# A change to a kernel

A Trainium2 kernel in Tile. Each change is traced through the code before it is run; then its result is given, and at the end why.

## The inputs

From the reference program:

~~~python
kernel_name = 'mk_flamingo_gated_d2_seqx_r4_af06a6'
~~~

The reference program's inputs, by name, type and shape:

~~~text
x: float32 [2, 1024, 256]
ctx_2048: float32 [2, 77, 512]
mask_BxS2_if0: int32 [2, 77]
g_xattn: float32 [2]
g_ffn: float32 [2]
L0_xattn_W_in: float32 [256, 256]
L0_xattn_b_in: float32 [256]
L0_xattn_g_res: float32 [256]
L0_xattn_g_init: float32 [512]
L0_ffn_Wr: float32 [256, 8]
L0_ffn_br: float32 [8]
L0_ffn_W1: float32 [8, 256, 1024]
L0_ffn_b1: float32 [8, 1024]
L0_ffn_W2: float32 [8, 1024, 256]
L0_ffn_b2: float32 [8, 256]
L1_xattn_w_qkv: float32 [768, 256]
L1_xattn_w_proj: float32 [256, 256]
L1_xattn_b_proj: float32 [256]
L1_ffn_gate_w: float32 [32, 256]
L1_ffn_w1: float32 [32, 256, 192]
L1_ffn_w3: float32 [32, 256, 192]
L1_ffn_w2: float32 [32, 192, 256]
L1_ffn_e_bias: float32 [32]
~~~

## The kernel

This version passes the check below. Parts that the changes do not touch are left out, as marked.

~~~python
import math
from contextlib import ExitStack, nullcontext
import numpy as np
import concourse.bacc as bacc
import concourse.bass as bass
import concourse.tile as tile
from concourse import bass_utils, mybir
from concourse.bass import ds
F32 = mybir.dt.float32
F16 = mybir.dt.float16
BF16 = mybir.dt.bfloat16
I32 = mybir.dt.int32
AF = mybir.ActivationFunctionType
ALU = mybir.AluOpType
AX = mybir.AxisListType
PSUM = bass.MemoryType.PSUM
DRAM = bass.MemoryType.DRAM
P = 128
D = 256
S = 1024
# ... lines 21 to 30 left out
XA = 2
G0 = 4
LO0 = tuple(range(16))
STEPS = ((0,0),(0,1),(3,0),(3,1),(3,2),(3,3),(3,4),(3,5))
STAGE = (1, 2, 3, 4, 5, 6, 7, None)
# ... lines 36 to 43 stand in the diff
    for m in least:
        new = best + m
        for t in range(m + 1, cap // P + 1):
            c = (t - 1) * P + 1
            new[c:] = np.maximum(new[c:], best[:tokens + 1 - c] + t)
# ... lines 49 to 51 left out
FIXED0 = [(e, w) for e, n in enumerate(LEAST0) for w in range(n)]
# ... lines 53 to 58 left out
BIG = float(1 << 18)
EPS = 1e-5
NH, HD = 16, 16
NKT = S // P + 1
VW = 17
CLIM = 800.0
# ... lines 65 to 71 stand in the diff
C_H0 = C_E + 32
C_H1 = C_H0 + 4
C_N = C_H1 + 4
Q_WIN, Q_GR, Q_BIN, Q_GI, Q_BR, Q_G4, Q_EB, Q_BP, Q_WR, Q_GW, Q_B1, Q_N = (
    0, 512, 514, 770, 1026, 1034, 1038, 1070, 1326, 1342, 1406, 1470)
def make_consts():
# ... lines 78 to 84 stand in the diff
    dt = -math.log(-math.expm1(logp))
    a = math.exp(-dt)
    b = math.exp(logp)
    q = np.arange(NC2)
    d = q[None, :] - q[:, None]
    with np.errstate(over="ignore", under="ignore"):
        c[:NC2, C_LMT:C_LMT + NC2] = np.where(d >= 0, b * a ** np.maximum(d, 0).astype(np.float64), 0.0)
# ... lines 92 to 94 left out
    for at, e, least, n in ((C_H0, E0, LEAST0, 3), (C_H1, E1, LEAST1, 2)):
# ... lines 96 to 100 left out
def drain(g):
    for _ in g:
        pass
class Chain:
    def __init__(self, gens):
        self.gens = list(gens)
    def add(self, g):
        self.gens.append(g)
    def step(self):
        while self.gens:
            try:
                next(self.gens[0])
                return True
            except StopIteration:
                self.gens.pop(0)
        return False
    def rest(self):
        while self.step():
            pass
class Prog:
    def __init__(self, nc, tc, io, stop=None):
        self.nc, self.tc, self.io, self.stop = nc, tc, io, stop
        self.gather = None
    def rsqrt(self, pool, v, n):
        nc = self.nc
        y = pool.tile([P, n], F32, tag="nr_y", name="nr_y")
        t = pool.tile([P, n], I32, tag="nr_t", name="nr_t")
        a = pool.tile([P, n], F32, tag="nr_a", name="nr_a")
        nc.vector.tensor_scalar(t[:], v.bitcast(I32), 1, None, ALU.logical_shift_right)
        nc.vector.tensor_scalar(y[:].bitcast(I32), t[:], -1.0, float(0x5F3759DF), ALU.mult, ALU.add)
        for _ in range(3):
# ... lines 132 to 135 left out
    def stats(self, pool, xs, mul, add, bufs=None):
        nc = self.nc
        n = len(xs)
        mv = pool.tile([P, n, 2], F32, tag=f"ln_mv{bufs}", name="ln_mv", bufs=bufs)
        v = pool.tile([P, n], F32, tag="ln_v", name="ln_v")
        for i, x in enumerate(xs):
            st = pool.tile([P, 6], F32, tag="ln_st", name="ln_st")
            nc.vector.bn_stats(st[:], x)
            nc.vector.bn_aggr(mv[:, i, :], st[:])
        nc.vector.tensor_scalar(v[:], mv[:, :, 1], mul, add, ALU.mult, ALU.add)
        return mv, self.rsqrt(pool, v[:], n)
    def scale_of(self, pool, tot, n):
        nc = self.nc
        t = pool.tile([P, n], I32, tag="sc_t", name="sc_t")
        u = pool.tile([P, 2, n], I32, tag="sc_u", name="sc_u")
        sv = pool.tile([P, 2, n], I32, tag="sc_s", name="sc_s")
        f = pool.tile([P, n], F32, tag="sc_f", name="sc_f")
        nc.vector.tensor_copy(f[:], tot)
        nc.vector.tensor_scalar(t[:], f[:].bitcast(I32), 23, None, ALU.logical_shift_right)
        nc.vector.tensor_scalar(t[:], t[:], 1.0, None, ALU.add)
        nc.vector.tensor_scalar(t[:], t[:], 1, None, ALU.logical_shift_right)
# ... lines 157 to 160 left out
    def split3(self, pool, dst, src, shape, r=None):
# ... lines 162 to 165 left out
        nc.vector.tensor_tensor(r, src, dst[0], ALU.subtract)
        nc.vector.tensor_copy(dst[1], r)
        nc.vector.tensor_tensor(dst[2], r, dst[1], ALU.subtract)
    def setup(self, cp):
# ... lines 170 to 172 left out
        cst = cp.tile([P, C_N], F32, name="cst")
        par = cp.tile([P, Q_N], F32, name="par")
        self.cst, self.par = cst, par
        self.mi = cp.tile([NC2, 2], I32, name="mi")
        nc.sync.dma_start(self.mi[:], io["mask"])
        nc.sync.dma_start(cst[:], io["cst"])
# ... lines 179 to 181 left out
        self.ident = cst[:, C_ID:C_ID + P]
        self.ones = cst[:, C_ONE:C_ONE + P]
        self.lti = cst[:, C_LTI:C_LTI + P]
        self.pcol = cst[:, C_P:C_P + 1]
        idh = cp.tile([P, P], F16, name="idh")
# ... lines 187 to 193 stand in the diff
        nc.vector.tensor_copy(self.idb[:], self.ident)
        tg = cp.tile([P, 4], F32, name="tg")
        self.tg = tg
    def depool_common(self, cp, wp, pp, big):
        nc, cst, par = self.nc, self.cst, self.par
# ... lines 199 to 205 left out
        pb = pp.tile([NC2, 512], F32, tag="pm", name="pb", bufs=1)
        nc.tensor.matmul(pb[:, 0:2], self.lti[:NC2, :NC2], mf[:], start=True, stop=True)
# ... lines 208 to 210 left out
        nc.vector.tensor_scalar(ng[:], bi[:], 0.0, float(S), ALU.is_lt, ALU.mult)
# ... lines 212 to 216 left out
        bt = big[1][:NC2, 3072:3584].bitcast(F32)
        nc.vector.tensor_scalar(bt, par[:NC2, Q_BIN:Q_BIN + D], tg0[:NC2], None, ALU.mult)
# ... lines 219 to 226 left out
        nc.vector.tensor_scalar(ss[:], ss[:], 1.0 / 512, EPS, ALU.mult, ALU.add)
        r = self.rsqrt(wp, ss[:], 2)
        self.oh, self.dep = [], []
        return dict(cx=cx, bi=bi, io_t=io_t, p1=p1, bt=bt, r=r, big=big[1], r3=big[0][:NC2, 3072:3584].bitcast(F32))
    def depool(self, b, C, cp, wp, pp):
        nc, cst, par = self.nc, self.cst, self.par
# ... lines 233 to 235 left out
        bm = C["big"][:NC2, S:3 * S].bitcast(F32)
        for h in range(2):
            pc = pp.tile([NC2, 512], F32, tag="pth", name="pc", bufs=2)
            nc.tensor.matmul(pc[:], self.on16[:NC2, :NC2], hit[:, 512 * h:512 * h + 512], start=True, stop=True)
            nc.scalar.activation(bm[:, 512 * h:512 * h + 512], pc[:], AF.Sign)
        nc.vector.tensor_tensor_scan(bm, bm, bm, 0.0, ALU.add, ALU.bypass)
        nc.vector.tensor_scalar(bm, bm, 1.0, float(NC2), ALU.max, ALU.min)
        oh = cp.tile([NC2, S], BF16, name=f"oh{b}")
        nc.vector.tensor_scalar(oh[:], bm, C["p1"][:], None, ALU.is_equal)
        self.oh.append(oh)
# ... lines 246 to 248 left out
        pd = pp.tile([NC2, 512], F32, tag="pm", name="pd", bufs=1)
        nc.tensor.matmul(pd[:, :D], cst[:NC2, C_LMT:C_LMT + NC2], hp, start=True, stop=True)
        nc.vector.scalar_tensor_tensor(hp, pd[:, :D], tg0[:NC2], C["bt"], ALU.mult, ALU.add)
        dep = cp.tile([NC2, 3, D], BF16, name=f"dep{b}")
        self.split3(wp, [dep[:, q, :] for q in range(3)], hp, [NC2, D], C["r3"])
        self.dep.append(dep)
    def shift_scale(self, pool, mv, r, n, tag):
        nb = pool.tile([P, n], F32, tag=tag, name=tag, bufs=4)
        self.nc.vector.scalar_tensor_tensor(nb[:], mv[:, :, 0], -1.0, r, ALU.mult, ALU.mult)
        return nb
    def layer0_stats(self, tiles, wp):
        nc = self.nc
        mv, r = self.stats(wp, [self.x[:, i, :] for i in tiles], 1.0 + EPS, EPS * EPS, 4)
# ... lines 262 to 268 left out
        pt = pp.tile([P, 2, P], F32, tag="pt", name="pt", bufs=2)
# ... lines 270 to 273 left out
        py = pp.tile([P, D], F32, tag="py", name="py")
# ... lines 275 to 280 left out
    def router(self, g, R, wp, pp):
        nc, tc = self.nc, self.tc
        E, K = R["E"], R["K"]
        G = R["G"]
        tiles = list(range(G * g, G * g + G))
        mv, r = self.stats(wp, [self.x[:, i, :] for i in tiles], 1.0, EPS)
# ... lines 287 to 337 left out
        w = R["wp"].tile([P, G, E], F32, tag="w", name="w", bufs=NT // G if R["kind"] == "softmax" else 2)
# ... lines 339 to 374 left out
        wk = wp.tile([P, G, 3, K], F32, tag="wk", name="wk")
# ... lines 376 to 426 left out
    def prefill(self, R, zt, e=None):
# ... lines 428 to 441 left out
    def tables(self, R, cp, wp, pp):
        nc, cst = self.nc, self.cst
# ... lines 444 to 499 left out
        sp = wp.tile([P, NS], F32, tag="t_sp", name="t_sp")
# ... lines 501 to 555 left out
    def w0_prep(self, es, W, pp, tag="pw", bufs=1, after=None):
# ... lines 557 to 569 left out
        pt = pp.tile([P, m], F32, tag=tag, name="pt_w2", bufs=bufs)
# ... lines 571 to 604 left out
        self.gather = nc.gpsimd.indirect_dma_start(out=xg[:], out_offset=None, in_=R["xd"][:],
                                     in_offset=bass.IndirectOffsetOnAxis(ap=it[:, 0:1], axis=0))
# ... lines 607 to 621 left out
        pt = pp.tile([P, 4, P], F16, tag="pt", name="pt", bufs=1)
# ... lines 623 to 626 left out
        return dict(xg=xg, w1=w1, xt=xt, r=rs, fixed=fixed)
# ... lines 628 to 654 left out
        c.update(hh=hh, hl=hl, sc=sc, ix=ix)
# ... lines 656 to 661 left out
        py = pp.tile([P, 2, D], F32, tag="py", name="py", bufs=2)
# ... lines 663 to 673 left out
    def y_out(self, j, R, ix, y):
# ... lines 675 to 682 left out
        R["ysc"].append(b)
    def y_early(self, R, b, mine, other):
        if other in R["kinds"]:
            self.tc.declare_no_dep(b.ins, group=R["name"] + other, reason="the first batch's rows are in the first slots")
        self.tc.add_to_no_dep_group(R["name"] + mine, b.ins)
        R["kinds"].add(mine)
        if mine == "early":
            data = mybir.DependencyInfo(mybir.DependencyClass.Sync, mybir.DependencyReason.DATA)
            self.tc.add_manual_dep(b.ins, R["ysc"][R["first"] - 1].ins.name, data)
    def qkv_weights(self, A, cp, sp, pp, tag):
        nc, io = self.nc, self.io
        def stage(name):
            return sp.tile([P, 2048], F32, tag="wst", name=name)
# ... lines 696 to 701 left out
        yield
# ... lines 703 to 706 left out
        nc.vector.tensor_reduce(cn.rearrange("p h b -> p b h"), cs.rearrange("p b (h d) -> p b h d", h=NH), AX.X, ALU.add)
        cm = cx[:, 1568:1584]
        nc.vector.tensor_reduce(cm, cn, AX.X, ALU.max)
        pt = pp.tile([P, 512], F32, tag=tag, name="ct", bufs=1)
        nc.tensor.transpose(pt[:NH, 0:P], cm, self.ident)
        ch = cx[:NH, 1584:1585]
        nc.vector.tensor_reduce(ch, pt[:NH, 0:P], AX.X, ALU.max)
        dg = cx[:NH, 1600:1616]
        nc.vector.tensor_scalar(dg, self.ident[:NH, :NH], ch, None, ALU.mult)
        pt = pp.tile([P, 512], F32, tag=tag, name="cb", bufs=1)
        nc.tensor.matmul(pt[:, 0:NH], self.ones[:NH], dg, start=True, stop=True)
        nc.vector.tensor_copy(A["kb"][:], pt[:, 0:NH])
        yield
# ... lines 720 to 724 left out
        for k in range(2):
            nc.scalar.activation(sq, tv[:, k], AF.Square, accum_out=ss[:, k:k + 1])
            nc.vector.tensor_reduce(hs[:, k, :], sq[:, D:2 * D].rearrange("p (h d) -> p h d", h=NH), AX.X, ALU.add)
        yield
        pt = pp.tile([P, 512], F32, tag=tag, name="pt_q", bufs=1)
        for k in range(2):
            nc.tensor.matmul(pt[:, 0:1], self.ones, ss[:, k:k + 1], start=(k == 0), stop=(k == 1))
        for k in range(2):
            nc.tensor.matmul(pt[:, NH:2 * NH], self.ones, hs[:, k, :], start=(k == 0), stop=(k == 1))
        s, si = self.scale_of(cp, pt[:, 0:1], 1)
        A["inv"] = si
        nc.vector.scalar_tensor_tensor(A["kb"][:], pt[:, NH:2 * NH], 258.0, A["kb"][:], ALU.mult, ALU.max)
        yield
        for k in range(2):
            nc.scalar.activation(w16[:, k, 0, :], tv[:, k], AF.Identity, scale=s)
            nc.vector.scalar_tensor_tensor(w16[:, k, 1, :], tv[:, k], s, w16[:, k, 0, :], ALU.mult, ALU.subtract)
        nc.sync.dma_start(A["wqd"][:], w[:, 0:6 * D].bitcast(F16))
        yield
    def attn_weights(self, A, cp, tp):
        nc, io = self.nc, self.io
        A["w"] = cp.tile([P, 2, 2, 3 * D], F16, name="wqkv16")
        nc.sync.dma_start(A["w"][:].rearrange("p k s n -> p (k s n)"), A["wqd"][:])
        wpj = tp.tile([P, 2, D], F32, name="wproj", bufs=1)
        nc.sync.dma_start(wpj[:], io["w_projT"].rearrange("(k p) n -> p k n", p=P))
# ... lines 749 to 755 stand in the diff
        nc.sync.dma_start(cx[:NC2], self.io["ctx"].rearrange("b p d -> p b d"))
        A["cx"] = cx
        for b in range(2):
            V = cp.tile([P, NKT * NH * VW + 16], F32, name=f"vaug{b}")
            nc.gpsimd.memset(V[:, (NKT - 1) * NH * VW:], 0.0)
            Vv = V[:, 0:NKT * NH * VW].rearrange("p (t h d) -> p t h d", t=NKT, h=NH)
            if b:
                nc.gpsimd.memset(Vv[:, 0:NKT - 1, :, HD:VW], 1.0)
            else:
                nc.sync.dma_start(V[:, 0:(NKT - 1) * NH * VW], A["vd"][:])
# ... lines 766 to 772 stand in the diff
        kt = cp.tile([P, NKT, 4, KW], BF16, name="ksp")
        nc.gpsimd.memset(kt[:, NKT - 1], 0.0)
        nc.gpsimd.memset(kt[:, 0:NKT - 1, :, 96:KR], 1.0)
        nc.gpsimd.memset(kt[:NC2, NKT - 1, :, 96:KR], 1.0)
        A["qsp"], A["ksp"] = qt, kt
    def attn_qkv(self, b, j, mv, r, A, wp, pp, tags, bufs, xp=None):
        nc = self.nc
        x = self.x[:, 8 * b + j, :]
        m = j % mv.shape[1]
        xn = wp.tile([P, D], F32, tag="xna", name="xna", bufs=bufs)
        nc.vector.tensor_scalar(xn[:], x, mv[:, m, 0:1], r[:, m:m + 1], ALU.subtract, ALU.mult)
        xh = wp.tile([P, 2 * D], F16, tag="xha", name="xha", bufs=bufs)
        nc.vector.tensor_copy(xh[:, 0:D], xn[:])
        nc.vector.tensor_tensor(xh[:, D:2 * D], xn[:], xh[:, 0:D], ALU.subtract)
        yield
        pt = pp.tile([P, 4, P], F16, tag=tags[4], name="pt_a", bufs=tags[5])
# ... lines 789 to 792 left out
        yield
# ... lines 794 to 801 left out
        yield
# ... lines 803 to 807 left out
        qe = wp.tile([P, 512], F32, tag="qe", name="qe", bufs=bufs)
        if b:
            vo = A["V"][b][1][:, j, :, 0:HD]
        else:
            vt = wp.tile([P, NH, VW], F32, tag="vt", name="vt", bufs=bufs)
            nc.gpsimd.memset(vt[:, :, HD:VW], 1.0)
            vo = vt[:, :, 0:HD]
        vi = pv[:].rearrange("p (h d) -> p h d", h=NH)
        if b:
            nc.vector.tensor_scalar(qe[:], pq[:], inv, None, ALU.mult)
            nc.vector.tensor_scalar(vo, vi, inv, None, ALU.mult)
        else:
            nc.scalar.activation(qe[:], pq[:], AF.Identity, scale=inv)
            nc.scalar.activation(vo, vi, AF.Identity, scale=inv)
            nc.sync.dma_start(A["vd"][:, j * NH * VW:(j + 1) * NH * VW], vt[:].rearrange("p h d -> p (h d)"))
        sq = wp.tile([P, D], F32, tag="sqa", name="sqa", bufs=1)
        nc.gpsimd.tensor_tensor(sq[:], qe[:, 0:D], qe[:, 0:D], ALU.mult)
        nc.vector.tensor_reduce(A["qn"][b][:, j, :], sq[:].rearrange("p (h d) -> p h d", h=NH), AX.X, ALU.add)
        for s in range(2):
            nc.sync.dma_start(A["qkd"][b].rearrange("g p t s c -> p t s g c")[:, j, s],
                              qe[:, D * s:D * s + D].rearrange("p (g c) -> p g c", g=4))
# ... lines 829 to 851 stand in the diff
        if side == 0:
            sp, dst = A["qsp"], A["qT"][b, hg]
        else:
# ... lines 855 to 863 stand in the diff
            rc = wp.tile([P, 1, 4, HD], F32, tag="src", name="src", bufs=1)
            cs = A["cx"][:NC2, b:b + 1, 64 * hg:64 * hg + 64].rearrange("p t (h d) -> p t h d", h=4)
            parts.append((sp[:NC2, 8:9], cs, rc[:NC2]))
        for v, x, rr in parts:
            nc.vector.tensor_copy(v[:, :, :, 0:16], x)
            nc.vector.tensor_tensor(rr, x, v[:, :, :, 0:16], ALU.subtract)
            nc.vector.tensor_copy(v[:, :, :, 16:32], rr)
            if side == 0:
                nc.vector.tensor_tensor(v[:, :, :, 32:48], rr, v[:, :, :, 16:32], ALU.subtract)
# ... lines 873 to 875 left out
            else:
                nc.vector.tensor_tensor(v[:, :, :, 48:64], rr, v[:, :, :, 16:32], ALU.subtract)
# ... lines 878 to 880 left out
        yield
        if side == 0:
            c = A["cneg"][b][:, :, 4 * hg:4 * hg + 4]
            r1 = wp.tile([P, 8, 4], F32, tag="s3c", name="s3c")
            nc.vector.tensor_copy(sp[:, :, :, 96], c)
            nc.vector.tensor_tensor(r1[:], c, sp[:, :, :, 96], ALU.subtract)
            nc.vector.tensor_copy(sp[:, :, :, 97], r1[:])
            nc.vector.tensor_tensor(sp[:, :, :, 98], r1[:], sp[:, :, :, 97], ALU.subtract)
        for t0 in range(0, n, 2):
            m = min(2, n - t0)
            pt = pp.tile([KR, 2, 4, P], BF16, tag="pa", name="pt_h")
            for t in range(m):
                for h in range(4):
                    nc.tensor.transpose(pt[:, t, h, :], sp[:, t0 + t, h, 0:KR], self.idb[:])
            d = dst[:, :, P * t0:P * (t0 + m)].rearrange("p h (t c) -> p t h c", t=m)
            (nc.scalar.copy if act and (t0 // 2) % 2 else nc.vector.tensor_copy)(d, pt[:, 0:m])
            yield
    def attn_tiles(self, b, hg, side, A, ap):
        if side == 0:
            A["qT"][b, hg] = ap.tile([KR, 4, S], BF16, tag="qT", name="qT", bufs=2)
        else:
            A["kT"][b, hg] = ap.tile([KR, 4, NKT * P], BF16, tag="kT", name="kT", bufs=2)
    def attn_max(self, b, A, ap, wp, pp):
        nc = self.nc
        for side in range(2):
            self.attn_tiles(b, 0, side, A, ap)
        for hg in range(4):
# ... lines 908 to 913 stand in the diff
            for t in range(8):
                mx = wp.tile([P, 4, 2], F32, tag="mx", name="mx")
                pc = pp.tile([P, 4, NC2], F32, tag="pm", name="pc_m", bufs=1)
                for h in range(4):
                    q = qT[0:96, h, P * t:P * t + P]
                    ps = pp.tile([P, 2, 512], F32, tag="ps", name="ps_m")
                    for c in range(2):
                        nc.tensor.matmul(ps[:, c, :], q, kT[0:96, h, 512 * c:512 * c + 512], start=True, stop=True)
                    nc.vector.tensor_reduce(mx[:, h, 0:1], ps[:].rearrange("p a b -> p (a b)"), AX.X, ALU.max)
                    nc.tensor.matmul(pc[:, h, :], q, kT[0:96, h, S:S + NC2], start=True, stop=True)
                nc.vector.tensor_reduce(mx[:, :, 1], pc[:], AX.X, ALU.max)
                m = wp.tile([P, 4], F32, tag="mneg", name="mneg")
                nc.vector.tensor_tensor(m[:], mx[:, :, 0], mx[:, :, 1], ALU.max)
                nc.vector.tensor_scalar(A["cneg"][b][:, t, 4 * hg:4 * hg + 4], m[:], -1.0, None, ALU.mult)
    def attn_heads(self, b, hg, qb, A, wp, pp):
        nc = self.nc
        qT, kT, V = A["qT"][b, hg], A["kT"][b, hg], A["V"][b][0]
# ... lines 931 to 933 left out
        for kt in range(NKT + 1):
            cur = []
            if kt < NKT:
                for pr in range(2):
                    ps = pp.tile([P, 2, 512], F32, tag="ps", name="ps")
                    for u in range(2):
                        h = 2 * pr + u
                        nc.tensor.matmul(ps[:, u, :], kT[:, h, P * kt:P * kt + P], qT[:, h, q0:q0 + 512],
                                         start=True, stop=True)
                    pe = wp.tile([P, 2, 512], F32, tag="pexp", name="pexp", bufs=4)
                    nc.scalar.activation(pe[:], ps[:], AF.Exp)
                    cur.append(pe)
            if prev is not None:
                for u in range(4):
                    v = VW * (NH * (kt - 1) + 4 * hg + u)
                    nc.tensor.matmul(acc[32 * u:32 * u + 32, :], V[:, v:v + 32], prev[u // 2][:, u % 2, :],
                                     start=(kt == 1), stop=(kt == NKT))
            prev = cur
            yield
        ot = wp.tile([P, 512], F32, tag="ot", name="ot")
        nc.vector.tensor_copy(ot[:], acc[:])
        pt = pp.tile([P, 4, 4, 32], F32, tag="pa", name="pt_o")
        for t in range(4):
            nc.tensor.transpose(pt[:, t].rearrange("p h d -> p (h d)"), ot[:, P * t:P * t + P], self.ident)
# ... lines 958 to 960 left out
        nc.vector.tensor_tensor(o[:].rearrange("p t (g h d) -> p t g h d", g=4, h=4)[:, :, hg], pt[:, :, :, 0:HD],
                                rc[:, :, :, None].to_broadcast([P, 4, 4, HD]), ALU.mult)
    def attn_out(self, b, qb, t, A, wp, pp):
# ... lines 964 to 966 left out
        pt = pp.tile([P, 2, P], F32, tag="pa", name="pt_p")
        for k in range(2):
            nc.tensor.transpose(pt[:, k, :], o[:, t, P * k:P * k + P], self.ident)
        oT = wp.tile([P, 2, P], F32, tag="oT", name="oT", bufs=2)
        nc.vector.tensor_copy(oT[:], pt[:])
        py = pp.tile([P, D], F32, tag="pm", name="py_p", bufs=self.R1["tags"][3])
        for k in range(2):
            nc.tensor.matmul(py[:], oT[:, k, :], A["wpj"][:, k, :], start=(k == 0), stop=(k == 1))
        nc.vector.tensor_tensor(x, x, py[:], ALU.add)
        yield
    def attention(self, R0, dp, W1, route, after):
        nc, tc = self.nc, self.tc
        with ExitStack() as so:
            tp = so.enter_context(tc.tile_pool(name="att", bufs=2, side="right", reuse_waits="tile"))
            late = []
            def finish(b, qb, A, pp):
                for t in range(4):
                    yield from self.attn_out(b, qb, t, A, tp, pp)
                if route:
                    yield from route(2 * b + qb, tp, pp)
            with ExitStack() as st:
                pp = st.enter_context(tc.tile_pool(name="atp", bufs=2, space=PSUM, reuse_waits="tile"))
                self.attn_main(st, R0, dp, W1, tp, pp, finish, late)
            after()
            with tc.tile_pool(name="ltp", bufs=4, space=PSUM, reuse_waits="tile") as pp:
                self.R1["tags"] = ("pa", "pm", 4, 4)
                for a in late:
                    drain(finish(*a, pp))
    def attn_main(self, st, R0, dp, W1, tp, pp, finish, late):
        nc, tc = self.nc, self.tc
        ap = st.enter_context(tc.tile_pool(name="at", bufs=1, reuse_waits="tile"))
# ... lines 998 to 1005 stand in the diff
            for j in range(8):
                yield from self.attn_qkv(b, j, mv, r, A, wp, pp, ("pa", "pm", 2, 1, "pa", 2), 2)
                self.add_bp(8 * b + j, A)
        for i in range(8):
            self.add_bp(i, A)
        def split(b, hg, side, act=False):
            self.attn_tiles(b, hg, side, A, ap)
            yield from self.attn_split(b, hg, side, A, wp, pp, act)
# ... lines 1014 to 1028 stand in the diff
                A["o"][b, qb] = (tp if b else wp).tile([P, 4, D], F32, tag="otok", name="otok", bufs=2)
            for hg, qb in ORDER[b]:
                nxt = {(0, 0): (b, 1), (1, 0): (b, 2), (2, 0): (b, 3), (3, 0): (1, 0) if b == 0 else None}.get((hg, qb))
                if nxt == (1, 0):
                    bg.rest()
                    bound(1)
                if nxt:
                    first = Chain([split(*nxt, 1), split(*nxt, 0)])
                for _ in self.attn_heads(b, hg, qb, A, wp, pp):
                    first.step()
                    if (b, hg, qb) == (1, 2, 0):
# ... lines 1040 to 1042 left out
                if qb == 1 or (b, hg, qb) == (1, 2, 0):
                    first.rest()
                A["left"][b, qb] -= 1
                if A["left"][b, qb] == 0:
                    if (b, qb) == (1, 1):
                        late.append((b, qb, A))
# ... lines 1049 to 1052 left out
    def w1_tables(self, W):
# ... lines 1054 to 1056 left out
        def twice(v):
            return v[:, None, :].to_broadcast([P, 2, E1])
# ... lines 1059 to 1062 left out
    def w1_prep(self, e, W, sp, pp):
        nc, io = self.nc, self.io
        wf = sp.tile([P, 2, 2, I1], F32, tag="v_wf", name="v_wf")
        for n, src in enumerate(("w1", "w3")):
            nc.sync.dma_start(wf[:, :, n, :], io[src][e].rearrange("(k p) i -> p k i", p=P))
        w2 = sp.tile([P, 2, D], F32, tag="v_w2", name="v_w2")
# ... lines 1069 to 1071 left out
        yield
        ss = sp.tile([P, 2], F32, tag="v_ss", name="v_ss")
        for n, v in enumerate((wf[:].rearrange("p k n i -> p (k n i)"), w2[:].rearrange("p k d -> p (k d)"))):
            j = sp.tile([P, 768], BF16, tag="v_j", name="v_j", bufs=1)[:, 0:768 - 256 * n]
            nc.vector.scalar_tensor_tensor(j, v, 1.0, v, ALU.mult, ALU.mult, accum_out=ss[:, n:n + 1])
        yield
        pt = pp.tile([P, 2], F32, tag="pa", name="pt_v")
        nc.tensor.matmul(pt[:], self.ones, ss[:], start=True, stop=True)
        tx = sp.tile([P, 2], I32, tag="v_tx", name="v_tx")
        nc.vector.tensor_scalar(tx[:], pt[:].bitcast(I32), 2.0 ** 23, None, ALU.add)
        nc.vector.tensor_scalar(tx[:], tx[:], 24, None, ALU.logical_shift_right)
        sc = W["sc"][:, :, :, e]
        nc.vector.tensor_scalar(sc[:, 0].bitcast(I32), tx[:], -2.0 ** 23, 201.0 * 2 ** 23, ALU.mult, ALU.add)
        nc.vector.tensor_scalar(sc[:, 1].bitcast(I32), tx[:], 2.0 ** 23, 53.0 * 2 ** 23, ALU.mult, ALU.add)
        yield
        wo = sp.tile([P, W1N], F16, tag="v_wo", name="v_wo", bufs=1)
# ... lines 1088 to 1093 left out
        yield
# ... lines 1095 to 1100 left out
        nc, R = self.nc, self.R1
# ... lines 1102 to 1113 left out
        return dict(xg=xg)
# ... lines 1115 to 1117 left out
        pt = pp.tile([P, 4, P], F16, tag="pt", name="pt", bufs=2)
# ... lines 1119 to 1148 left out
        c.update(a=a, sc=sc, ix=ix)
# ... lines 1150 to 1152 left out
        pt = pp.tile([P, 2, 2, P], F16, tag="pa", name="pt_a", bufs=2)
# ... lines 1154 to 1156 left out
        at = wp.tile([P, 2, 2, P], F16, tag="aT", name="aT")
# ... lines 1158 to 1162 left out
        at, r = c["at"], c["r"] + 8 * I1
        wv = W["w"][:, 0:ne, :].rearrange("p e c -> p (e c)")
        py = pp.tile([P, D], F32, tag="py", name="py", bufs=2)
# ... lines 1166 to 1174 left out
    def moe1_weights(self, W):
        nc = self.nc
        mp = W["st"].enter_context(self.tc.tile_pool(name="m1", bufs=1, reuse_waits="tile"))
# ... lines 1178 to 1182 left out
    def moe1(self, R, W):
        nc, tc = self.nc, self.tc
        with ExitStack() as st:
            mp = st.enter_context(tc.tile_pool(name="m1t", bufs=1, side="right", reuse_waits="tile"))
            pp = st.enter_context(tc.tile_pool(name="m1p", bufs=2, space=PSUM, reuse_waits="tile"))
            R["tags"] = ("pt", "py", 2, 2)
            with ExitStack() as s2:
                tp = s2.enter_context(tc.tile_pool(name="tabv", bufs=1, side="right", reuse_waits="tile"))
                R["vals"] = W["vals"] = [tp.tile([P, 2, E1], F32, name=f"v1_{n}") for n in range(3)]
                self.w1_tables(W)
                self.tables(R, mp, s2.enter_context(tc.tile_pool(name="tab1", bufs=1, side="right", reuse_waits="tile")), pp)
            wp = st.enter_context(tc.tile_pool(name="m1w", bufs=2, side="right", reuse_waits="tile"))
            st.enter_context(tc.manual_schedule(engines={mybir.EngineType.SP}))
            def slots(j0, j1):
                ctx = {}
                for t in range(j0, j1 + 5):
# ... lines 1199 to 1208 left out
                    if j0 <= t - 5 < j1:
                        self.slot1_down(t - 5, ctx.pop(t - 5), R, W, wp, pp)
            slots(0, MAIN1)
            self.more(R, MORE1, slots)
        W["st"].close()
        with ExitStack() as st:
            wp = st.enter_context(tc.tile_pool(name="c1w", bufs=NT, reuse_waits="tile"))
            yv = R["y"][0:T * K1, :].rearrange("(i p k) d -> p i k d", p=P, k=K1)
            ov = self.io["out"].rearrange("b (i p) d -> p (b i) d", p=P)
            for i in range(NT):
                yt = wp.tile([P, K1, D], F32, tag="yt", name="yt")
                nc.sync.dma_start(yt[:], yv[:, i])
                nc.vector.tensor_tensor(yt[:, 0:2, :], yt[:, 0:2, :], yt[:, 2:4, :], ALU.add)
                nc.gpsimd.tensor_tensor(yt[:, 0, :], yt[:, 0, :], yt[:, 1, :], ALU.add)
                nc.vector.tensor_tensor(yt[:, 0, :], self.x[:, i, :], yt[:, 0, :], ALU.add)
                nc.scalar.dma_start(ov[:, i, :], yt[:, 0, :])
    def run(self):
        nc, tc, io = self.nc, self.tc, self.io
        with ExitStack() as top:
            cp = top.enter_context(tc.tile_pool(name="cp", bufs=1, reuse_waits="tile"))
            dp = top.enter_context(tc.tile_pool(name="dp", bufs=1, space=DRAM))
            self.setup(cp)
            R1 = dict(name="r1", G=4, E=E1, K=K1, least=LEAST1, passes=C_H1, n=2, first=FIRST1, kinds=set(), NS=NS1, kind="sigmoid", gate=self.tg[:, 3:4], wmul=W1N, npay=7, nxn=2, one=1, act=False, lo=(),
                      tags=("pa", "pm", 2, 1), sc=[], ysc=[], w=[], bias=self.par[:, Q_EB:Q_EB + E1])
            R1["xd"] = dp.tile([(E1 + 1) * REG, row_words(K1)], I32, name="xd1")
            R1["y"] = dp.tile([T * K1 + NS1 * P, D], F32, name="y1")
            self.R1 = R1
# ... lines 1236 to 1244 stand in the diff
                    drain(self.combine0(range(8, NT), R0, wp, "yt", 3))
                self.dump()
                return
            R1["mk"] = R1["wp"] = top.enter_context(tc.tile_pool(name="mk1", bufs=2, reuse_waits="tile"))
            W1["st"] = top.enter_context(ExitStack())
# ... lines 1250 to 1258 left out
    def moe0(self, cp, dp):
        nc, tc, io, cst = self.nc, self.tc, self.io, self.cst
        with ExitStack() as st:
            mp = st.enter_context(tc.tile_pool(name="m0", bufs=1, reuse_waits="tile"))
            R = dict(name="r0", G=G0, E=E0, K=K0, least=LEAST0, passes=C_H0, n=3, first=FIRST0, kinds=set(), NS=NS0, kind="softmax", gate=self.tg[:, 2:3], wmul=1, tags=("pth", "pm", 2, 1), sc=[], ysc=[], w=[], npay=16, nxn=4, act=True, lo=LO0)
            R["xd"] = dp.tile([T, row_words(K0)], I32, name="xd0")
# ... lines 1265 to 1274 left out
            st.enter_context(tc.manual_schedule(engines={mybir.EngineType.SP}))
            with ExitStack() as s2:
# ... lines 1277 to 1285 left out
                C = self.depool_common(w1p, tw, pp, [W[n][:, E0 - 1, :] for n in ("w1", "w")])
# ... lines 1287 to 1298 left out
                nc.vector.tensor_reduce(W["b1sq"][:], bq[:], AX.X, ALU.add)
# ... lines 1300 to 1309 left out
                nc.vector.tensor_scalar(R["noff"][:], cst[:, C_E:C_E + E0], -1.0, BIG, ALU.mult, ALU.add)
                preps = Chain(self.w0_prep(es, W, pp, "pm", 1, lambda: self.xth) for es in PREP)
                def front(g):
                    for i in range(4):
                        self.layer0(4 * g + i, *st0[g], i, wp, pp)
                        yield
# ... lines 1316 to 1320 left out
                zt = tw.tile([P, row_words(K1)], I32, name="zt")
# ... lines 1322 to 1324 left out
                for g in range(NT // G0):
# ... lines 1326 to 1329 left out
                    for n, _ in enumerate(self.router(g, R, wp, pp)):
# ... lines 1331 to 1338 left out
            with ExitStack() as s2:
# ... lines 1340 to 1343 left out
                sp = s3.enter_context(tc.tile_pool(name="m0w", bufs=2, reuse_waits="tile"))
                qkv = Chain([])
                preps = Chain(self.w0_prep((e,), W, pp) for e in range(PREP[-1][-1] + 1, E0))
                def slots(j0, j1):
                    ctx = {}
                    for t in range(j0, j1 + 2):
# ... lines 1350 to 1355 left out
                        if j0 <= t - 2 < j1:
                            self.slot0_down(t - 2, ctx.pop(t - 2), R, W, wp, pp)
                def beside(t):
                    if t == 1:
                        self.w0_load(7, W, sp)
                    for _ in range(LATE.get(t, 0)):
                        preps.step()
                    if t == QT:
                        preps.rest()
                        qkv.add(self.qkv_weights(self.A, cp, sp, pp, "pw"))
                    if t == QS:
# ... lines 1367 to 1369 left out
                    for _ in range(QN if t >= FIRST0 + QD else t <= QS):
# ... lines 1371 to 1374 left out
                qkv.rest()
                self.more(R, MORE0, slots)
        return R
    def first_qkv(self, R, wp, sp, pp):
        nc, A = self.nc, self.A
# ... lines 1380 to 1393 stand in the diff
        nc.tensor.transpose(pw[:E0, :P], R["w"][i // R["G"]][:, i % R["G"], :], self.ident)
        wt = wp.tile([E0, P], F32, tag="wt", name="wt", bufs=1)
        nc.scalar.copy(wt[:], pw[:E0, :P])
        pb2 = pp.tile([P, 512], F32, tag="py", name="pb2")
        nc.tensor.matmul(pb2[:, :D], wt[:], b2[:], start=True, stop=True)
        nc.vector.tensor_tensor(self.x[:, i, :], self.x[:, i, :], pb2[:, :D], ALU.add)
    def combine0(self, tiles, R, wp, tag, bufs, early=False):
        nc = self.nc
        yv = R["y"][0:T * K0, :].rearrange("(i p k) d -> p i k d", p=P, k=K0)
        for i in tiles:
            yt = wp.tile([P, K0, D], F32, tag=tag, name="yt", bufs=bufs)
# ... lines 1405 to 1411 stand in the diff
             w1="L1_ffn_w1", w3="L1_ffn_w3", w2="L1_ffn_w2")
def host_arrays(inputs):
    inp = {k: np.asarray(v) for k, v in inputs.items()}
    a = {k: np.ascontiguousarray(inp[v]) for k, v in NAMES.items()}
    a["mask"] = np.ascontiguousarray(inp["mask_BxS2_if0"].T)
# ... lines 1417 to 1420 left out
    def rows(v):
        return np.broadcast_to(v[None, :], (P, v.shape[0]))
    a["par"] = np.ascontiguousarray(np.concatenate([
        halves(inp["L0_xattn_W_in"].T), inp["L0_xattn_g_res"].reshape(2, P).T, rows(inp["L0_xattn_b_in"]),
        rows(inp["L0_xattn_g_init"][:D]), rows(inp["L0_ffn_br"]), rows(inp["g_xattn"]), rows(inp["g_ffn"]),
        rows(inp["L1_ffn_e_bias"]), rows(inp["L1_xattn_b_proj"]), halves(inp["L0_ffn_Wr"]),
        halves(inp["L1_ffn_gate_w"].T), inp["L0_ffn_b1"].reshape(E0 * 8, P).T], axis=1))
    a["cst"] = make_consts()
    return a
def build(arrays, stop=None):
    nc = bacc.Bacc("TRN2", target_bir_lowering=False, num_devices=1)
    io = {k: nc.dram_tensor(k, v.shape, mybir.dt.from_np(v.dtype), kind="ExternalInput").ap()
          for k, v in arrays.items()}
    io["out"] = nc.dram_tensor("out", (2, S, D), F32, kind="ExternalOutput").ap()
# ... lines 1435 to 1442 left out
~~~

## The check

Each version is built for the chip and then run in the instruction-level simulator with its race detector on. The run must end, and the outputs must be finite and agree with the reference within bounds. A version can fail by a data race, a semaphore race, a deadlock, NaN or inf, wrong values, a read of memory that it has not written, or a refusal by the build. The simulator fills memory that was never written with NaN and refuses most reads of bytes that still belong to an earlier tile. Tile gives a tile its slot at its first write; tiles of one tag take their slots in the order in which the code first writes them, while other ready work may be reordered; a deadlock over slots is found when the kernel is built.

## Change 1, to the kernel above

~~~diff
--- before.py
+++ after.py
@@ -36,8 +36,10 @@
 NORM_ACT = (0, 1)
 LATE = {t: 2 for t in range(17)}
 W1ACT = 99
-QT, QS, QN, QD = 17, 24, 5, 2
+QT, QS, QN, QD = 17, 24, 4, 2
 QTAGS = ("py", "pw", 2, 1, "pw", 1)
+QCUTS, QB = ((0, 2), (2, 4), (4, 6), (6, 8)), 1
+FIRST = (1, 0, 1, 1)
 WAHEAD = 18
 def most_slots(tokens, cap, least):
     best = np.zeros(tokens + 1, np.int64)
@@ -65,7 +67,7 @@
 KR, KW = 99, 100
 ORDER = (((0, 0), (0, 1), (1, 0), (1, 1), (2, 0), (2, 1), (3, 0), (3, 1)),
          ((0, 0), (0, 1), (1, 0), (1, 1), (2, 0), (3, 0), (3, 1), (2, 1)))
-C_ID, C_US, C_ONE, C_LTI, C_LMT = 0, 128, 256, 384, 512
+C_ID, C_ONE, C_LTI, C_LMT = 0, 128, 256, 384
 C_J = C_LMT + NC2
 C_P = C_J + NJ
 C_E = C_P + 1
@@ -78,7 +80,6 @@
     c = np.zeros((P, C_N), np.float32)
     i = np.arange(P)
     c[:, C_ID:C_ID + P] = np.eye(P)
-    c[:, C_US:C_US + P] = i[:, None] < i[None, :]
     c[:, C_ONE:C_ONE + P] = 1.0
     c[:, C_LTI:C_LTI + P] = i[:, None] <= i[None, :]
     logp = -0.001
@@ -187,7 +188,7 @@
         us16 = cp.tile([P, P], F16, name="us16")
         on16 = cp.tile([P, P], F16, name="on16")
         nc.vector.tensor_copy(idh[:], self.ident)
-        nc.vector.tensor_copy(us16[:], cst[:, C_US:C_US + P])
+        nc.vector.tensor_tensor(us16[:], self.lti, self.ident, ALU.subtract)
         nc.vector.memset(on16[:], 1.0)
         self.idh, self.us16, self.on16 = idh, us16, on16
         self.idb = cp.tile([P, P], BF16, name="idb")
@@ -749,7 +750,7 @@
         nc.vector.tensor_scalar(wpj[:], wpj[:], self.tg[:, 1:2], None, ALU.mult)
         bp = tp.tile([P, D], F32, name="bproj", bufs=1)
         nc.vector.tensor_scalar(bp[:], self.par[:, Q_BP:Q_BP + D], self.tg[:, 1:2], None, ALU.mult)
-        A.update(wpj=wpj, bp=bp, V=[], qkh={}, qT={}, kT={}, o={}, cneg=[])
+        A.update(wpj=wpj, bp=bp)
     def attn_setup(self, A, cp):
         nc = self.nc
         cx = cp.tile([P, 2, 2 * D], F32, name="cx1")
@@ -766,7 +767,6 @@
             nc.gpsimd.memset(Vv[:NC2, NKT - 1, :, HD:VW], 1.0)
             nc.vector.tensor_copy(Vv[:NC2, NKT - 1, :, 0:HD], cx[:NC2, b, D:2 * D].rearrange("p (h d) -> p h d", h=NH))
             A["V"].append((V, Vv))
-            A["cneg"].append(cp.tile([P, 8, NH], F32, name=f"cneg{b}"))
             if b:
                 A["qn"].append(cp.tile([P, 8, NH], F32, name=f"qn{b}"))
         qt = cp.tile([P, 8, 4, KW], BF16, name="qsp")
@@ -829,23 +829,27 @@
         yield
     def add_bp(self, i, A):
         self.nc.gpsimd.tensor_tensor(self.x[:, i, :], self.x[:, i, :], A["bp"][:], ALU.add)
-    def attn_bound(self, b, A, wp, pp):
-        nc = self.nc
-        a = wp.tile([P, 8, NH], F32, tag="ba", name="ba", bufs=1)
-        t = wp.tile([P, 8, NH], I32, tag="bt", name="bt", bufs=1)
-        nc.vector.tensor_tensor(a[:], A["qn"][b][:], A["kb"][:, None, :].to_broadcast([P, 8, NH]), ALU.mult)
-        nc.vector.tensor_scalar(t[:], a[:].bitcast(I32), 1, None, ALU.logical_shift_right)
-        nc.vector.tensor_scalar(t[:], t[:], 1.0, float(0x1FBD1DF5), ALU.mult, ALU.add)
-        nc.vector.tensor_scalar(A["cneg"][b][:], t[:].bitcast(F32), -1.05, None, ALU.mult)
-        m = wp.tile([P, 1], F32, tag="bm", name="bm", bufs=1)
-        nc.vector.tensor_reduce(m[:], a[:].rearrange("p a b -> p (a b)"), AX.X, ALU.max)
-        pt = pp.tile([1, P], F32, tag="pa", name="pt_b")
-        nc.tensor.transpose(pt[:], m[:], self.ident)
-        f = wp.tile([1, 1], F32, tag="bf", name="bf", bufs=1)
-        nc.vector.tensor_reduce(f[:], pt[:], AX.X, ALU.max)
-        fl = wp.tile([1, 1], I32, tag="bfl", name="bfl", bufs=2)
-        nc.vector.tensor_scalar(fl[:], f[:], CLIM, None, ALU.is_gt)
+    def attn_bound(self, b, A, wp, pp, tag, out):
+        nc = self.nc
+        cneg, fl = out
+        a = wp.tile([P, D], F32, tag="sqa", name="ba", bufs=1)[:, 0:8 * NH].rearrange("p (a b) -> p a b", a=8)
+        t = wp.tile([P, D], F32, tag="xna", name="bt")[:, 0:8 * NH].rearrange("p (a b) -> p a b", a=8).bitcast(I32)
+        nc.vector.tensor_tensor(a, A["qn"][b][:], A["kb"][:, None, :].to_broadcast([P, 8, NH]), ALU.mult)
+        nc.vector.tensor_scalar(t, a.bitcast(I32), 1, None, ALU.logical_shift_right)
+        nc.vector.tensor_scalar(t, t, 1.0, float(0x1FBD1DF5), ALU.mult, ALU.add)
+        nc.vector.tensor_scalar(cneg[:], t.bitcast(F32), -1.05, None, ALU.mult)
+        m = wp.tile([P, 512], F32, tag="qe", name="bm")
+        nc.vector.tensor_reduce(m[:, 0:1], a.rearrange("p a b -> p (a b)"), AX.X, ALU.max)
+        pt = pp.tile([P, 256], F32, tag=tag, name="pt_b", bufs=1)
+        nc.tensor.transpose(pt[:1, 0:P], m[:, 0:1], self.ident)
+        nc.vector.tensor_reduce(m[:1, 1:2], pt[:1, 0:P], AX.X, ALU.max)
+        nc.vector.tensor_scalar(fl[:], m[:1, 1:2], CLIM, None, ALU.is_gt)
+        A["cneg"].append(cneg)
         return fl
+    def attn_load(self, b, hg, A, wp, tag="qkh", bufs=2):
+        t = wp.tile([P, 2, 512], F32, tag=tag, name="qkh", bufs=bufs)
+        self.nc.sync.dma_start(t[:].rearrange("p a b -> p (a b)"), A["qkd"][b, hg].rearrange("p t s c -> p (t s c)"))
+        A["qkh"][b, hg] = t[:].rearrange("p a b -> p (a b)").rearrange("p (t s c) -> p t s c", t=8, s=2)
     def attn_split(self, b, hg, side, A, wp, pp, act=False):
         nc = self.nc
         n = 8 + side
@@ -855,9 +859,7 @@
             sp, dst = A["ksp"], A["kT"][b, hg]
         r = wp.tile([P, 8, 4, HD], F32, tag="sr", name="sr", bufs=1)
         if (b, hg) not in A["qkh"]:
-            t = wp.tile([P, 8, 2, 64], F32, tag="qkh", name="qkh")
-            nc.sync.dma_start(t[:], A["qkd"][b, hg])
-            A["qkh"][b, hg] = t
+            self.attn_load(b, hg, A, wp)
         src = A["qkh"][b, hg][:, :, side, :].rearrange("p t (h d) -> p t h d", h=4)
         parts = [(sp[:, 0:8], src, r[:])]
         if side:
@@ -908,6 +910,8 @@
             for side in range(2):
                 d = A["kT" if side else "qT"]
                 d[b, hg] = d[b, 0]
+                if not side:
+                    self.attn_load(b, hg, A, wp, "pexp", 4)
                 for _ in self.attn_split(b, hg, side, A, wp, pp):
                     pass
             qT, kT = A["qT"][b, hg], A["kT"][b, hg]
@@ -998,8 +1002,9 @@
         A = self.A
         wp = st.enter_context(tc.tile_pool(name="atw", bufs=2, reuse_waits="tile"))
         v1 = st.enter_context(tc.tile_pool(name="v1", bufs=2, reuse_waits="tile"))
+        self.attn_load(0, 0, A, wp)
+        self.attn_setup(A, ap)
         self.attn_weights(A, ap, tp)
-        self.attn_setup(A, ap)
         self.moe1_setup(tp)
         def proj(b):
             mv, r = self.stats(wp, [self.x[:, 8 * b + j, :] for j in range(8)], 1.0, EPS)
@@ -1014,15 +1019,21 @@
         prep = Chain(self.w1_prep(e, W1, v1, pp) for e in range(E1))
         bg = Chain([self.combine0(range(8, NT), R0, wp, "qkh", 2), proj(1)])
         def bound(b):
-            fl = self.attn_bound(b, A, wp, pp)
+            if b:
+                fl = self.attn_bound(1, A, wp, pp, "pm", (ap.tile([P, 8, NH], F32, name="cneg1"), ap.tile([1, 1], I32, name="flag1")))
+            else:
+                fl = A["flag"]
             with tc.If(nc.values_load(fl[0:1, 0:1], min_val=0, max_val=1) > 0):
                 qkh = A["qkh"]
                 A["qkh"] = {}
                 self.attn_max(b, A, ap, wp, pp)
                 A["qkh"] = qkh
         bound(0)
-        drain(split(0, 0, 1, True))
-        drain(split(0, 0, 0, True))
+        ks, qs = split(0, 0, 1, True), split(0, 0, 0, True)
+        for g in FIRST:
+            next((ks, qs)[g], None)
+        drain(ks)
+        drain(qs)
         A["left"] = {(b, qb): 4 for b in range(2) for qb in range(2)}
         for b in range(2):
             for qb in range(2):
@@ -1236,9 +1247,10 @@
             W1 = dict(wd=dp.tile([P * E1, W1N], F16, name="w1wd"))
             W1["sc"] = cp.tile([P, 2, 2, E1], F32, name="w1sc")
             self.W1 = W1
-            self.A = dict(kb=cp.tile([P, NH], F32, name="kb"), qn=[cp.tile([P, 8, NH], F32, name="qn0")],
+            self.A = dict(kb=cp.tile([P, NH], F32, name="kb"), cneg=[], V=[], qkh={}, qT={}, kT={}, o={}, qn=[cp.tile([P, 8, NH], F32, name="qn0")],
                           wqd=dp.tile([P, 12 * D], F16, name="wqd"), vd=dp.tile([P, 8 * NH * VW], F32, name="vd"),
                           qkd=dp.tile([2, 4, P, 8, 2, 64], F32, name="qkd"))
+            self.bound0 = cp.tile([P, 8, NH], F32, name="cneg0"), cp.tile([1, 1], I32, name="flag0")
             R0 = self.moe0(cp, dp)
             if self.stop == "x2":
                 with tc.tile_pool(name="c0w", bufs=1, reuse_waits="tile") as wp:
@@ -1380,14 +1392,20 @@
         A["w"] = wp.tile([P, 2, 2, 3 * D], F16, name="wqkv0")
         nc.sync.dma_start(A["w"][:].rearrange("p k s n -> p (k s n)"), A["wqd"][:])
         yield
-        st = []
-        for h in range(2):
-            for _ in self.combine0(range(4 * h, 4 * h + 4), R, wp, "yt0", 2, True):
-                pass
-            st.append(self.stats(sp, [self.x[:, 4 * h + j, :] for j in range(4)], 1.0, EPS, 2))
+        st = {}
+        def rows(tiles):
+            drain(self.combine0(tiles, R, wp, "yt0", 2, True))
+            mv, r = self.stats(sp, [self.x[:, i, :] for i in tiles], 1.0, EPS, 2)
+            for n, i in enumerate(tiles):
+                st[i] = mv[:, n:n + 1, :], r[:, n:n + 1]
+        cuts = QCUTS
+        rows(range(*cuts[0]))
         for j in range(8):
-            mv, r = st[j // 4]
-            yield from self.attn_qkv(0, j, mv, r, A, wp, pp, QTAGS, 1, sp)
+            for c in cuts[1:]:
+                if c[0] == j + QB:
+                    rows(range(*c))
+            yield from self.attn_qkv(0, j, *st.pop(j), A, wp, pp, QTAGS, 1, sp)
+        A["flag"] = self.attn_bound(0, A, wp, pp, QTAGS[1], self.bound0)
     def b2_term(self, i, R, b2, wp, pp):
         nc = self.nc
         pw = pp.tile([P, 512], F32, tag="py", name="pw")
@@ -1405,7 +1423,8 @@
             load = nc.sync.dma_start(yt[:], yv[:, i])
             if early:
                 self.y_early(R, load, "early", "late")
-            nc.gpsimd.tensor_tensor(yt[:, 0, :], yt[:, 0, :], yt[:, 1, :], ALU.add)
+            with self.tc.issue_after(self.gather.ins) if early else nullcontext():
+                nc.gpsimd.tensor_tensor(yt[:, 0, :], yt[:, 0, :], yt[:, 1, :], ALU.add)
             nc.vector.tensor_tensor(self.x[:, i, :], self.x[:, i, :], yt[:, 0, :], ALU.add)
             yield
 NAMES = dict(x="x", ctx="ctx_2048", W1="L0_ffn_W1", W2="L0_ffn_W2", b2="L0_ffn_b2",
~~~

### Trace

1. Hunks in order.
- Constants: `QN` 5 to 4; new `QCUTS`, `QB = 1`, `FIRST`.
- `C_US` removed from `cst`; later columns move down by 128.
- `us16` becomes `lti - ident`.
- `attn_weights` no longer resets `V, qkh, qT, kT, o, cneg`.
- `attn_setup` drops the `cneg{b}` tiles.
- `attn_bound` borrows tags `sqa`, `xna`, `qe` and a passed PSUM tag; writes passed `cneg`, `fl`. New `attn_load` with shape [P,2,512].
- `attn_split` loads through `attn_load`.
- `attn_max` loads under tag `pexp`, bufs 4.
- `attn_main` preloads (0,0) and runs `attn_setup` before `attn_weights`.
- `bound(0)` reads `A["flag"]`; `bound(1)` uses tag `pm`; first k and q splits interleave.
- `run` adds dict keys and `bound0` in `cp`.
- `first_qkv` combines in pairs and computes bound 0 at its end.
- `combine0` puts the early GpSimd add behind `self.gather`.

2. Constants. `lti` is `i <= j` and `ident` is `i == j`, so the difference is `i < j`, the old `C_US` block. The values 0 and 1 are exact in F16. Both inputs are slices of `cst` starting at partition 0, so they start in the same quadrant. `C_J`, `C_P`, `C_E`, `C_N` derive from `C_LMT`, and host and kernel share them. No printed line still names `C_US`.

3. Dictionary order. `attn_setup` appends to `A["V"]`, which now exists from `run`. `A["cneg"]` gets `cneg0` in `first_qkv` and `cneg1` in `bound(1)`, so indices 0 and 1 match the batches. `bound(1)` is called at `nxt == (1, 0)` before `split(1, 0, ...)` is stepped, and it appends before `attn_max(1)` reads `A["cneg"][1]`. `qkv.rest()` in `moe0` precedes `attn_main`; the line adding `first_qkv` to that chain is left out. With `QN = 4` any remainder falls to `rest()`.

4. Pair combining in `first_qkv`. `rows(0..1)` runs first. At j=0 no cut has `c[0] == 1`. At j=1, `rows(2..3)`; j=3, `rows(4..5)`; j=5, `rows(6..7)`; j=7 looks for 8 and finds none. Every `st.pop(j)` finds its entry. `mv` is [P,1,2], so `m = j % 1 = 0` selects the right token tile.

5. Do the stats slots suffice? `ln_mv2` has bufs 2 and `nr_y` lives in `sp`, bufs 2. The third set is written at j=3 and needs the slot of set 1, last read by `xn` at j=1. The fourth is written at j=5 and needs the slot of set 2, last read at j=3. Each release comes earlier in code order on VectorE. Other users of `nr_y` in `sp` would sit in left-out lines.

6. Bound 0 tags. `attn_qkv` is called here with `bufs` 1, so in this `wp` the tags `xna` and `qe` carry `bufs=1`. The new lines `tag="xna", name="bt"` and `tag="qe", name="bm"` pass no `bufs`. The pool passed as `wp` to `first_qkv` is created in left-out lines. `wqkv0` is allocated in it without `bufs`, which fits a pool of one buffer but does not prove it. In `atw` the pool has bufs 2 and `attn_qkv` passes 2, which agrees. `sqa` states 1 in both places. PSUM tag `pw` has 1 in `QTAGS` and `w0_prep`; tag `pm` has 1 in `attn_max` and in `attn_main`'s tags.

7. Lifetimes in `attn_bound`. `a`, `t`, `m` use three different tags, each holding one tile at a time. The previous holders from `attn_qkv` at j=7 are released by reads that do not depend on the bound. `qn0` is fully written by j=0..7. `kb` comes from `qkv_weights`, which precedes the `wqd` load.

8. Reads of partly written tiles. `a` and `t` cover columns 0:128, written before being read. `m[:, 0:1]` is written on all partitions, then transposed into `pt[:1, 0:P]`: input [128,1], output [1,128], fp32. `m[:1, 1:2]` is written and read on partition 0 only. `pt_b` is 1 KiB, inside one bank. `fl` is [1,1] I32 as before.

9. `attn_load` layout. `qkd[b, hg]` is [P,8,2,64], contiguous 1024 floats per partition, and the tile is 2×512 = 1024 floats, 4096 bytes. The view `p t s c` restores the old indexing, and `[:, :, side, :]` gives [P,8,64]. The `pexp` tile is also [P,2,512] F32 with bufs 4, so that tag does not grow. The preload of (0,0) reads `qkd[0,0]`, stored by `first_qkv`; it is a pool tile, so Tile tracks the dependency.

10. Does the preload deadlock against the `If`? It holds one `qkh` slot across the block. Inside, `A["qkh"] = {}` and `if not side:` loads under `pexp` before side 0, so `attn_split` never allocates `qkh` there. Four loads meet four slots. For batch 0 no `pexp` tile exists yet. For batch 1, `bound(1)` falls between heads calls, where every `pe` has been read by its accumulating matmul. The saved dictionary is restored afterwards.

11. `qkh` slots afterwards. The preload is released after the first steps of both first splits. `combine0` tiles of `bg` and the loads for (0,1) onward then share two slots, each load read by the chain `first`. The preload adds no holder past `drain(qs)`.

12. Interleave. `FIRST` indexes `(ks, qs)`: q, k, q, q. The q step fills `qsp` columns through `sr`; the k step fills `ksp` and allocates the next `sr` (bufs 1). Is the first `sr` finished? The printed reads of `rr` in the q step end at `v[..., 32:48]`, before the first `yield`; lines 873 to 875 and 878 to 880 are left out but also precede it. The later q steps use `s3c`, `cneg0` and `pa`. Each `pa` tile is written, copied out and released within one step. q needs 5 steps and k 6; the drains finish them. `qT` and `kT` have separate tags.

13. `issue_after(self.gather.ins)`. With `early` set, `self.gather` has been assigned by slot loads already traced. The edge makes the add follow a gather traced earlier, so it points forward in code order. The add waits on `yt`, whose load depends on `ysc[first - 1]`. The gather reads `xd` and an index tile and needs an `xg` slot freed by earlier slots, none of which reads `yt` or the combined `x`. The later `rows` calls now issue their `yt` loads on the manually scheduled SP queue among later slots. `y_early` places them in the same no-dependency group and adds the manual edge for each load, so their source rows are ordered.

14. Space. `cst` shrinks by 512 bytes per partition; `cneg0` adds 512 bytes and `flag0` one padded slot to `cp`. `atw` loses `ba`, `bt`, `bm`, `bf`, `bfl`. The total cannot be formed from the printed lines; growth is small.

15. Weighing. No printed line leads to a fault. The open points are the buffer count of the pool behind the `xna` and `qe` tags in step 6 and the total space, either of which would surface as a build refusal. The riskiest new access is the preloaded `qkh` tile living across the `If`, closed by `self.attn_load(b, hg, A, wp, "pexp", 4)`. The forecast is a pass.

Verdict before the run: it passes the check (chance of passing: 72 in 100).

### Result

The version passed the check.

## Why change 1 passed

A near version deadlocked:

~~~text
DeadlockException: Deadlock detected!
Tile qkh_7900 (needed by I-7896, BassTileConditionalBlock from kernel.py::1024) is waiting for a slot of tag 'qkh' (without tag= or offset=, a tile's tag is its name) of pool 'atw' (bufs=2); only 1 of that tag's slots is held (by qkh_7839), but this control-flow block can't start until as many are free as its body uses.
Tile v_wf_9730 (needed by I-9731, InstDMACopy from kernel.py::1076) is waiting for a slot of tag 'v_wf' (without tag= or offset=, a tile's tag is its name) of pool 'v1' (bufs=2); all of that tag's slots are held by v_wf_9352, v_wf_9514.
[cut]
~~~

From that version to this one:

~~~diff
--- before.py
+++ after.py
@@ -847,8 +847,8 @@
         A["cneg"].append(cneg)
         return fl
-    def attn_load(self, b, hg, A, wp):
-        t = wp.tile([P, 8, 2, 64], F32, tag="qkh", name="qkh")
-        self.nc.sync.dma_start(t[:], A["qkd"][b, hg])
-        A["qkh"][b, hg] = t
+    def attn_load(self, b, hg, A, wp, tag="qkh", bufs=2):
+        t = wp.tile([P, 2, 512], F32, tag=tag, name="qkh", bufs=bufs)
+        self.nc.sync.dma_start(t[:].rearrange("p a b -> p (a b)"), A["qkd"][b, hg].rearrange("p t s c -> p (t s c)"))
+        A["qkh"][b, hg] = t[:].rearrange("p a b -> p (a b)").rearrange("p (t s c) -> p t s c", t=8, s=2)
     def attn_split(self, b, hg, side, A, wp, pp, act=False):
         nc = self.nc
@@ -911,4 +911,6 @@
                 d = A["kT" if side else "qT"]
                 d[b, hg] = d[b, 0]
+                if not side:
+                    self.attn_load(b, hg, A, wp, "pexp", 4)
                 for _ in self.attn_split(b, hg, side, A, wp, pp):
                     pass
~~~

The weakest place was the new preload `self.attn_load(0, 0, A, wp)` in `attn_main`. It takes one of the two `qkh` slots of `atw` and holds it across the `tc.If` of `bound(0)`, since its readers are the splits traced after the block, which write `ksp` and `qsp` as the block's body does. The kernel before the change held no `qkh` tile there.

The rule comes from the message: a control-flow block "can't start until as many are free as its body uses". In the near version `attn_max` left the loads to `attn_split`, which with `A["qkh"] = {}` loads under `qkh` for each of 4 head groups. The message shows `qkh_7900` waiting while `qkh_7839` holds 1 of 2 slots. The message does not name its line, but the preload is the only printed `qkh` tile written before a `tc.If` and read after it. That slot is released only after the block, so the build finds a cycle. The `v_wf` wait is likely a consequence; the message is cut.

This version adds `self.attn_load(b, hg, A, wp, "pexp", 4)` under `if not side:`. It fills `A["qkh"][b, hg]` before either split looks, so the body allocates no `qkh` tile. All 4 `pexp` slots can be free at entry: none is used before `bound(0)`, and before `bound(1)` every `pe` has its reading matmul traced. The shape [P, 2, 512] F32 equals that of `pe`, 4096 bytes per partition. The near version yields no program; this version on a chip is not run.

The trace in hindsight. Step 10 decided it: it asked whether the preload deadlocks against the `If` and closed on the `pexp` load, the line the near version lacks. Steps 3, 5, 6, 12 and 13 rested on left-out lines: where `first_qkv` is chained, other users of `nr_y`, the pool behind `xna` and `qe`, the unprinted part of the first split step, and where the gather's index tile and `xg` are allocated. The result settles the two open doubts: the build accepted `bt` and `bm` without a stated `bufs`, and the space fits.

To carry over. When a load is hoisted above a `tc.If`, list the tags the block's body allocates and check that the hoisted tile, whose readers come after the block, does not hold a slot the body needs free at entry.
